# A change to a kernel

A Trainium2 kernel in Tile. Each change is traced through the code before it is run; then its result is given, and at the end why.

## The inputs

The reference program's inputs, by name, type and shape:

~~~text
L0_attn_x: float32 [2, 2048, 256]
L0_attn_ln_gamma: float32 [256]
L0_attn_ln_beta: float32 [256]
L0_attn_W_in: float32 [1024, 256]
L0_attn_conv_w: float32 [512, 1, 4]
L0_attn_conv_b: float32 [512]
L0_attn_W_out: float32 [256, 512]
L0_attn_A: float32 [16, 16]
L0_attn_Bm: float32 [16, 512]
L0_attn_Cm: float32 [16, 512]
L0_ffn_Wq: float32 [256, 512]
L0_ffn_bq: float32 [512]
L0_ffn_bn_gamma: float32 [64]
L0_ffn_bn_beta: float32 [64]
L0_ffn_sub_key0: float32 [32, 32]
L0_ffn_sub_key1: float32 [32, 32]
L0_ffn_expert_down: float32 [256, 256]
L0_ffn_expert_up: float32 [256, 256]
L1_attn_Wq: float32 [256, 256]
L1_attn_bq: float32 [256]
L1_attn_Wk: float32 [256, 256]
L1_attn_bk: float32 [256]
L1_attn_Wv: float32 [256, 256]
L1_attn_bv: float32 [256]
L1_attn_Wo: float32 [256, 256]
L1_attn_bo: float32 [256]
L1_ffn_gate_w: float32 [8, 256]
L1_ffn_gate_b: float32 [8]
L1_ffn_w1: float32 [8, 256, 1024]
L1_ffn_b1: float32 [8, 1024]
L1_ffn_w2: float32 [8, 1024, 256]
L1_ffn_b2: float32 [8, 256]
~~~

## The kernel

This version passes the check below. Parts that the changes do not touch are left out, as marked.

~~~python
from contextlib import ExitStack
import numpy as np
import concourse.bass as bass
import concourse.tile as tile
from concourse import mybir
from concourse._compat import with_exitstack
F32 = mybir.dt.float32
I32 = mybir.dt.int32
AF = mybir.ActivationFunctionType
ALU = mybir.AluOpType
AX = mybir.AxisListType
PSUM = bass.MemoryType.PSUM
DRAM = bass.MemoryType.DRAM
P = 128
B, L, D = 2, 2048, 256
T = B * L
NT = T // P
SW = 512
NST = T // SW
TPS = SW // P
SPB = L // SW
EPS = 1e-5
DI, DS, DC = 512, 16, 4
NI = DI // P
TAU = 4
NBLK = SW // TAU
PERIOD, SLOT = 68.0, 17.0
PLAN = dict(
    n2=-10, n2T=-5.5, v=-0.5, e=3, x0=2.5, c0=7, x1=10, c1=14, x2=17, c2=21,
    x3=22, c3=37, r0=9, r1=12.5, r2=16.5, r3=20, s=25, n1=8, n1T=13, z0=23,
    z1=32, z2=42, z3=48, y0=32, y1=38, y2=44, y3=50, rs=46, o0=59, o1=63.5,
    q0=31, q1=34, q2=41, q3=41, g0=51, g1=61, root0=50, root1=68, root2=85, root3=102,
    tile=57, turn=81, up=101.5, ls=145, xn1=151.5, bo=158, xn1T=156.5, gate=162, choose=171, count=185,
    place=193, sent0=198, sent1=205, sent2=206, sent3=212,
)
ZW = 2048
NPC = 2
PH, PQ, PK = 8, 64, 32
PE_N = 256
SENT = -5.0
GONE = -1e30
# ... lines 42 to 52 stand in the diff
def layers_kernel(
    ctx: ExitStack,
    tc: tile.TileContext,
    x: bass.AP,
    w_in: bass.AP,
    wx_nat: bass.AP,
    a_nat: bass.AP,
    a_tr: bass.AP,
    bm_tr: bass.AP,
    cm: bass.AP,
    w_out: bass.AP,
    wq0: bass.AP,
    key0: bass.AP,
    key1: bass.AP,
    e_down: bass.AP,
    e_up: bass.AP,
    w_rope: bass.AP,
    wv: bass.AP,
    bv: bass.AP,
    wo: bass.AP,
    bo: bass.AP,
    gate_w: bass.AP,
    gate_b: bass.AP,
    w1: bass.AP,
# ... lines 77 to 83 left out
):
    nc = tc.nc
    V, S, G, PE = nc.vector, nc.scalar, nc.gpsimd, nc.tensor
    keep = ctx.enter_context(tc.tile_pool(name="keep", bufs=1))
    dram = ctx.enter_context(tc.tile_pool(name="dram", bufs=1, space=DRAM))
# ... lines 89 to 92 left out
    pp = keep.tile([P, PP_N], F32, name="pp")
# ... lines 94 to 98 left out
    for st in range(NST):
        nc.sync.dma_start(xr[:, st * TPS:(st + 1) * TPS, :], x_t[:, st * TPS:(st + 1) * TPS, :])
        if st == 0:
            nc.sync.dma_start(pp, pp_in)
            nc.sync.dma_start(small, c_small)
    G.memset(nhalf, -0.5)
    ident = mats[:, M_ID, :]
    def col(c, n=1):
        return pp[:, c:c + n]
    buf = dram.tile([E * CAP, D], F32, name="buf")
    eout = dram.tile([E * CAP, D], F32, name="eout")
    def transposed(psum_pool, src, dc, tag="tp"):
        ps = psum_pool.tile([P, SW], F32, tag=tag, name="ps_tp")
        for k in range(TPS):
            PE.transpose(ps[:, k * P:(k + 1) * P], src[:, k, dc * P:(dc + 1) * P], ident)
        return ps
    with tc.tile_pool(name="xt", bufs=1) as xt:
        xnT1 = xt.tile([P, 2, T], F32, name="xnT1")
        with ExitStack() as c1:
            wp = c1.enter_context(tc.tile_pool(name="l0_w", bufs=1))
            w_in_sb = wp.tile([P, 2, 2 * DI], F32, name="w_in_sb")
            w_out_sb = wp.tile([P, NI, D], F32, name="w_out_sb")
            wq_sb = wp.tile([P, 2, PH * PQ], F32, name="wq_sb")
            down_sb = wp.tile([P, 2, PE_N], F32, name="down_sb")
            up_sb = wp.tile([P, 2, D], F32, name="up_sb")
            gate_sb = wp.tile([P, 2, E], F32, name="gate_sb")
            gb = wp.tile([P, E], F32, name="gb")
            bo_b = wp.tile([P, D], F32, name="bo_b")
            cpad = wp.tile([P, TAU, DI], F32, name="cpad")
            bw = wp.tile([P, 2, 32], F32, name="bw")
            lt = wp.tile([P, P], F32, name="lt")
            tt = wp.tile([DS, TAU, 32], F32, name="tt")
            pw = wp.tile([DS, 12, DS], F32, name="pw")
            dg = wp.tile([P, NPC, DC, P], F32, name="dg")
            kb = wp.tile([P, P], F32, name="kb")
            bn_a = wp.tile([P, 1], F32, name="bn_a")
            bn_b = wp.tile([P, NI], F32, name="bn_b")
            cnt = wp.tile([P, E], F32, name="cnt")
            s1 = wp.tile([P, NT], F32, name="s1")
            b1 = wp.tile([P, NT], F32, name="b1")
            s1p = wp.tile([P, NT], F32, name="s1p")
            s2 = wp.tile([P, NT], F32, name="s2")
            b2n = wp.tile([P, NT], F32, name="b2n")
            halo, carry = [], []
            for b in range(B):
                halo.append(wp.tile([P, NI, DC - 1], F32, name=f"halo{b}"))
                carry.append(wp.tile([DS, 1], F32, name=f"carry{b}"))
            with ExitStack() as c0:
                wk = c0.enter_context(tc.tile_pool(name="s_k", bufs=1))
                ps1 = c0.enter_context(tc.tile_pool(name="s_p1", bufs=1, space=PSUM))
                ps2 = c0.enter_context(tc.tile_pool(name="s_p2", bufs=2, space=PSUM))
# ... lines 150 to 167 left out
                nc.scalar.dma_start(gb, gate_b.partition_broadcast(P))
                nc.scalar.dma_start(bo_b, bo.partition_broadcast(P))
# ... lines 170 to 173 left out
                for b in range(B):
# ... lines 175 to 180 left out
                for i in range(2):
                    xg.append(wk.tile([P, TPS, D + 1], F32, name=f"xg{i}"))
# ... lines 183 to 186 left out
                def gather_rows(st):
                    ts = slice(st * TPS, (st + 1) * TPS)
# ... lines 189 to 195 left out
                    G.tensor_scalar(s1[:, ts], v, EPS, None, ALU.add)
                    G.tensor_tensor(s1[:, ts], s1[:, ts], h, ALU.pow)
                    V.scalar_tensor_tensor(b1[:, ts], m, -1.0, s1[:, ts], ALU.mult, ALU.mult)
                    for k in range(TPS):
                        t = st * TPS + k
                        S.activation(
                            xg[st % 2][:, k, 0:D], xr[:, t, :], AF.Identity, bias=b1[:, t:t + 1], scale=s1[:, t:t + 1]
                        )
                    r2 = wk.tile([P, TPS], F32, name="r2", bufs=2)
                    G.tensor_tensor(r2, v, s1[:, ts], ALU.mult)
                    G.tensor_tensor(r2, r2, s1[:, ts], ALU.mult)
                    G.tensor_scalar(r2, r2, EPS, None, ALU.add)
                    G.tensor_tensor(r2, r2, h, ALU.pow)
                    G.tensor_tensor(s2[:, ts], s1[:, ts], r2, ALU.mult)
                    G.tensor_tensor(b2n[:, ts], b1[:, ts], r2, ALU.mult)
                    G.tensor_scalar(s1p[:, ts], s1[:, ts], 1.0, None, ALU.add)
# ... lines 212 to 223 left out
                def powers():
# ... lines 225 to 228 left out
                    V.tensor_copy(id32[:, 0:DS], ident[:DS, :DS])
# ... lines 230 to 233 left out
                    for r, k in enumerate((2, 4, 6, 8)):
# ... lines 235 to 237 left out
                    V.tensor_copy(t4[:, 3, 0:DS], ident[:DS, :DS])
# ... lines 239 to 262 left out
                    for i in range(NPC):
                        for k in range(DC):
                            V.tensor_scalar(dg[:, i, k, :], ident, col(PP_CW + DC * i + k), None, ALU.mult)
                    yield
                todo = powers()
                for st in range(NST):
                    gather_rows(st)
                    for _ in range(2):
                        next(todo, None)
# ... lines 272 to 274 left out
                kt = wk.tile([P, P], F32, name="kt")
                k2 = wk.tile([P, 1], F32, name="k2")
                G.memset(kn, 0.0)
                for q, src in enumerate((key0, key1, key0, key1)):
                    nc.sync.dma_start(kn[q * PK:(q + 1) * PK, q * PK:(q + 1) * PK], src)
                V.tensor_tensor(kt, kn, kn, ALU.mult)
                V.tensor_reduce(k2, kt, AX.X, ALU.add)
                V.tensor_scalar(k2, k2, 1e-24, None, ALU.max)
                G.tensor_tensor(k2, k2, nhalf[:, 0:1], ALU.pow)
                V.tensor_scalar(kn, kn, k2, None, ALU.mult)
                ps = ps1.tile([P, SW], F32, tag="mm", name="ps_mm")
                PE.transpose(ps[:, :P], kn, ident)
                V.tensor_copy(kb, ps[:, :P])
                gm = wk.tile([P, 2, D + 1], F32, name="gm")
                V.tensor_scalar(gm[:, 0, :], psg, 1.0 / T, None, ALU.mult)
                V.tensor_scalar(gm[:, 1, P:], psh, 1.0 / T, None, ALU.mult)
                ps = ps1.tile([P, SW], F32, tag="mm", name="ps_mm")
                PE.transpose(ps[:, :P], gm[:, 0, P:D], ident)
                V.tensor_copy(gm[:, 1, 0:P], ps[:, :P])
                wgw = wk.tile([P, 2, PH * PQ], F32, name="wgw")
                for o in range(2):
# ... lines 296 to 300 left out
                    V.tensor_tensor(wgw[:, o, :], ps, wq_sb[:, o, :], ALU.mult)
                psm = ps1.tile([P, 2 * NI], F32, tag="st", name="ps_st")
                one = mats[:, M_ONE, 0:1]
                for m in range(NI):
                    ms = slice(m * P, (m + 1) * P)
                    for dc in range(2):
                        PE.matmul(
                            psm[:, m:m + 1], wq_sb[:, dc, ms], gm[:, dc, D:], start=(dc == 0), stop=(dc == 1)
                        )
                    for dc in range(2):
                        PE.matmul(
                            psm[:, NI + m:NI + m + 1], wgw[:, dc, ms], one, start=(dc == 0), stop=(dc == 1)
# ... lines 313 to 317 left out
                V.tensor_tensor(dev, mq[:, 0:NI], mq[:, 0:NI], ALU.mult)
                V.tensor_tensor(mq[:, NI:], mq[:, NI:], dev, ALU.subtract)
                V.tensor_scalar(mq[:, NI:], mq[:, NI:], 0.0, None, ALU.max)
                V.tensor_tensor(mq[:, 0:NI], mq[:, 0:NI], col(PP_BQ, NI), ALU.add)
                V.tensor_reduce(acc1[:, 0:1], mq[:, 0:NI], AX.X, ALU.add)
# ... lines 323 to 327 left out
                V.tensor_tensor(dev, dev, dev, ALU.mult)
                V.tensor_tensor(dev, dev, mq[:, NI:], ALU.add)
                V.tensor_reduce(acc1[:, 1:2], dev, AX.X, ALU.add)
# ... lines 331 to 334 left out
                V.tensor_tensor(bn_a, acc1[:, 2:3], col(PP_BNG), ALU.mult)
                V.tensor_scalar(bn_b, col(PP_BQ, NI), mean, bn_a, ALU.subtract, ALU.mult)
                V.tensor_scalar(bn_b, bn_b, col(PP_BNB), None, ALU.add)
            for n in range(E * CAP * D // (P * ZW)):
                nc.sync.dma_start(buf_z[n], zero)
            wk = c1.enter_context(tc.tile_pool(name="l0_k", bufs=1))
            ps1 = c1.enter_context(tc.tile_pool(name="l0_p1", bufs=1, space=PSUM))
            ps2 = c1.enter_context(tc.tile_pool(name="l0_p2", bufs=2, space=PSUM))
            NG16 = PH * 2
            sc2 = []
            for i in range(2):
                sc2.append(wk.tile([P, NG16, PK + 4], F32, name=f"sc{i}"))
# ... lines 347 to 349 left out
            def at(t, f, *args):
                plan.append((t, len(plan), f, args))
            def mamba(st, t0):
                b = st // SPB
                rows = xr[:, st * TPS:(st + 1) * TPS, :]
                h = {}
                def affine(dst, src, k, bias, scale):
                    t = st * TPS + k
                    S.activation(dst[:, k, :], src[:, k, :], AF.Identity, bias=bias[:, t:t + 1], scale=scale[:, t:t + 1])
                def rows_twice(k):
# ... lines 360 to 362 left out
                    affine(h["xn2"], rows, k, b2n, s2)
                def rows_twice_turned(dc):
                    h["tp"] = transposed(ps1, h["xn2"], dc)
                def rows_twice_taken(dc):
                    S.activation(
                        h["xn2T"][:, dc, :], h["tp"], AF.Identity, bias=col(PP_BETA + dc), scale=col(PP_GAMMA + dc)
                    )
                def rows_once(k):
# ... lines 371 to 373 left out
                    affine(h["xn"], rows, k, b1, s1)
                def rows_once_turned(dc):
                    h["tp"] = transposed(ps1, h["xn"], dc)
                def rows_once_taken(dc):
                    S.copy(xnTs[st][:, dc, :], h["tp"])
# ... lines 379 to 398 left out
                def x_part(m):
                    xp = h["xp", m] = wk.tile([P, DC - 1 + SW], F32, name="xp", bufs=2)
                    h["xps", m] = proj(m)
                    S.copy(xp[:, 0:DC - 1], halo[b][:, m, :])
                def x_taken(m):
                    xp = h["xp", m]
                    S.copy(xp[:, DC - 1:], h["xps", m])
                    S.copy(halo[b][:, m, :], xp[:, SW:])
# ... lines 407 to 411 left out
                def conv_pe_gate(m):
                    S.activation(h["xc"][:, m, :], h["cp", m], AF.Sigmoid, bias=col(PP_CB + m))
                def conv_pe_end(m):
                    xc = h["xc"][:, m, :]
                    V.scalar_tensor_tensor(xc, h["cp", m], col(PP_CB + m), xc, ALU.add, ALU.mult)
                def conv_dve(m, k):
                    w = PP_CW + DC * m
                    xp = h["xp", m]
                    if k == 0:
                        acc = h["acc", m] = wk.tile([P, SW], F32, name="acc", bufs=2)
                        V.tensor_scalar(acc, xp[:, DC - 1:], col(w + DC - 1), col(PP_CB + m), ALU.mult, ALU.add)
                    else:
                        acc = h["acc", m]
                        V.scalar_tensor_tensor(acc, xp[:, k - 1:k - 1 + SW], col(w + k - 1), acc, ALU.mult, ALU.add)
                def conv_dve_gate(m):
                    S.activation(h["xc"][:, m, :], h["acc", m], AF.Sigmoid)
                def conv_dve_end(m):
                    G.tensor_tensor(h["xc"][:, m, :], h["acc", m], h["xc"][:, m, :], ALU.mult)
# ... lines 430 to 450 left out
                def states():
                    hx = h["hx"]
                    ps = h["sm"] = ps1.tile([P, SW], F32, tag="sm", name="ps_s")
# ... lines 454 to 462 left out
                def z_gate(m):
                    h["sz", m] = wk.tile([P, SW], F32, name="sz", bufs=2)
                    S.activation(h["sz", m], h["zps", m], AF.Sigmoid)
# ... lines 466 to 473 left out
                def y_gate(m):
                    xc = h["xc"][:, m, :]
                    G.tensor_tensor(xc, xc, h["sz", m], ALU.mult)
                def rows_sum(k):
                    affine(rows, rows, k, b1, s1p)
                def out(n):
                    ps = h["o", n] = ps2.tile([P, 2, D], F32, tag="mm", name="ps_o")
                    for k in range(2):
                        c0 = (2 * n + k) * P
                        for m in range(NI):
                            PE.matmul(
                                ps[:, k, :], h["xc"][:, m, c0:c0 + P], w_out_sb[:, m, :],
                                start=(m == 0), stop=(m == NI - 1),
                            )
                def out_end(n):
                    V.tensor_tensor(rows[:, 2 * n:2 * n + 2, :], rows[:, 2 * n:2 * n + 2, :], h["o", n], ALU.add)
                def go(name, f, *args, add=0.0):
                    at(t0 + PLAN[name] + add, f, *args)
# ... lines 492 to 531 left out
            def experts(st, t0):
                tok = slice(st * SW, (st + 1) * SW)
                rows = xr[:, st * TPS:(st + 1) * TPS, :]
# ... lines 535 to 543 left out
                def queries_taken(m):
                    ps = h["qps", m]
                    h["sq", m] = wk.tile([P, SW], F32, name="sq", bufs=2)
                    S.activation(h["sq", m], ps, AF.Square, bias=bn_b[:, m:m + 1], scale=bn_a)
                    S.activation(h["qn"][:, m, :], ps, AF.Identity, bias=bn_b[:, m:m + 1], scale=bn_a)
                def norms(m):
                    if m == 0:
                        h["psn"] = ps1.tile([P, TPS, NG16], F32, tag="ms", name="ps_ms")
                    sq = h.pop(("sq", m))
# ... lines 553 to 569 left out
                def gelus_taken(ec):
                    S.activation(h["gl"][:, ec, :], h["gps", ec], AF.Gelu)
# ... lines 572 to 577 left out
                def cosines_end(k):
                    V.tensor_tensor(
# ... lines 580 to 582 left out
                        ALU.mult,
                    )
                def largest(k, n):
                    if n == 0:
                        h["m8"] = wk.tile([P, NG16, 8], F32, name="m8", bufs=2)
                    for g in range(4 * n, 4 * n + 4):
                        V.max(h["m8"][:, g, :], sc2[k % 2][:, g, 0:PK])
                    if n == 3:
                        V.memset(h["m8"][:, :, 4:8], SENT)
                def exponentials(k):
# ... lines 593 to 595 left out
                    S.activation(h["ex"], sc2[k % 2][:, :, 0:PK], AF.Exp)
                    S.activation(h["e8"], h["m8"][:, :, 0:4], AF.Exp)
# ... lines 598 to 603 left out
                def weights(k):
                    ex = h["ex"]
                    V.scalar_tensor_tensor(ex, h["mr"][:, :, 0:PK], GONE / 10, ex, ALU.is_lt, ALU.mult)
                    sums = wk.tile([P, NG16], F32, name="sums", bufs=2)
                    V.tensor_reduce(sums, h["e8"], AX.X, ALU.add)
# ... lines 609 to 613 left out
                    V.tensor_reduce(t1, e4[:, :, 0, 8:], AX.X, ALU.add)
                    V.tensor_tensor(t1, t1, r2[:, :, 0], ALU.mult)
                    V.tensor_reduce(h["tail"], t1, AX.X, ALU.add)
                    h["e0"] = wk.tile([P, PH, 8], F32, name="e0", bufs=2)
                    V.tensor_tensor(r2[:, :, 0], r2[:, :, 0], r2[:, :, 1], ALU.mult)
                    V.tensor_tensor(
                        h["e0"], e4[:, :, 0, 0:8], r2[:, :, 0].unsqueeze(2).to_broadcast([P, PH, 8]), ALU.mult
                    )
                def products(k, n):
                    hs = slice(n * PH // 2, (n + 1) * PH // 2)
                    prod = wk.tile([P, PH // 2, 8, PK], F32, name="prod", bufs=4)
                    V.tensor_tensor(
# ... lines 626 to 628 left out
                        ALU.mult,
# ... lines 630 to 636 left out
                def pairs_turned(k):
                    ps = h["pt", k] = ps2.tile([P, 2, P], F32, tag="q", name="ps_q")
                    for ec in range(2):
                        for n in range(2):
                            PE.matmul(
                                ps[:, ec, :], h["pf", k, 0][:, n, ec * P:(ec + 1) * P], ident,
                                start=(n == 0), stop=(n == 1),
                            )
                def pairs_end(k):
                    here = slice(k * P, (k + 1) * P)
                    if k % 2 == 0:
                        h["cT"] = wk.tile([P, 2, 2 * P], F32, name="cT", bufs=2)
                    V.tensor_tensor(h["cT"][:, :, (k % 2) * P:(k % 2 + 1) * P], h["pt", k], h["gl"][:, :, here], ALU.mult)
                def up(n):
                    ps = h["up", n] = ps2.tile([P, 2, D], F32, tag="q", name="ps_o")
                    for k in range(2):
                        for ec in range(2):
                            PE.matmul(
                                ps[:, k, :], h["cT"][:, ec, k * P:(k + 1) * P], up_sb[:, ec, :], start=(ec == 0), stop=(ec == 1)
                            )
                def up_end(n):
                    V.tensor_tensor(rows[:, 2 * n:2 * n + 2, :], rows[:, 2 * n:2 * n + 2, :], h["up", n], ALU.add)
# ... lines 659 to 661 left out
                    for k in range(2 * n, 2 * n + 2):
                        V.bn_stats(h["stats"][:, k, :], rows[:, k, :])
                        V.bn_aggr(h["lm"][:, k, :], h["stats"][:, k, :])
                def scales():
# ... lines 666 to 669 left out
                    G.tensor_tensor(ls[:, 1, :], lm[:, :, 0], ls[:, 0, :], ALU.mult)
                    G.tensor_scalar(ls[:, 1, :], ls[:, 1, :], -1.0, None, ALU.mult)
                def normalised(k):
# ... lines 673 to 675 left out
                    S.activation(
                        h["xn1"][:, k, :], rows[:, k, :], AF.Identity, bias=ls[:, 1, k:k + 1], scale=ls[:, 0, k:k + 1]
                    )
                def with_bias():
                    G.tensor_tensor(rows, rows, bo_b.unsqueeze(1).to_broadcast([P, TPS, D]), ALU.add)
                def normalised_turned(dc):
                    h["tp"] = transposed(ps1, h["xn1"], dc)
                def normalised_taken(dc):
                    S.copy(xnT1[:, dc, tok], h["tp"])
                def gates():
                    h["pg"] = ps1.tile([P, TPS, E], F32, tag="ms", name="ps_ms")
                    for k in range(TPS):
                        c0 = st * SW + k * P
                        for dc in range(2):
                            PE.matmul(
                                h["pg"][:, k, :], xnT1[:, dc, c0:c0 + P], gate_sb[:, dc, :],
# ... lines 692 to 697 left out
                def chosen():
# ... lines 699 to 703 left out
                    V.tensor_reduce(r1, lg, AX.X, ALU.max)
                    V.tensor_tensor(el, lg, over_e(r1), ALU.subtract)
                    V.tensor_tensor(oh, lg, over_e(r1), ALU.is_equal)
                    V.tensor_tensor(oh, oh, over_t(small[:, 0:E]), ALU.mult)
                    V.tensor_reduce(r1, oh, AX.X, ALU.max)
                    V.tensor_tensor(oh, oh, over_e(r1), ALU.is_equal)
                def chosen_exp():
                    S.activation(h["el"], h["el"], AF.Exp)
                def counted():
                    pc = h["pc"] = ps1.tile([P, 2, TPS, E], F32, tag="ms", name="ps_ms")
                    oh_f = h["oh"].rearrange("p k e -> p (k e)")
                    for n, m in enumerate((M_TRI, M_ONE)):
                        PE.matmul(pc[:, n].rearrange("p k e -> p (k e)"), mats[:, m, :], oh_f, start=True, stop=True)
                def placed(n):
                    pc, oh = h["pc"], h["oh"]
                    if n == 0:
                        tp = h["tp"] = wk.tile([P, TPS], F32, name="tp")
                        V.tensor_reduce(tp, h["el"], AX.X, ALU.add)
# ... lines 722 to 731 left out
                    V.tensor_tensor(kp, kp, oh, ALU.mult)
                    V.tensor_tensor(base, base, over_t(small[:, E:2 * E]), ALU.add)
                    V.tensor_tensor(base, base, kp, ALU.mult)
                    kept = wk.tile([P, TPS], F32, name="kept")
                    slot = wk.tile([P, TPS], F32, name="slot")
                    V.tensor_reduce(kept, kp, AX.X, ALU.add)
                    V.tensor_reduce(slot, base, AX.X, ALU.add)
                    ts = slice(st * TPS, (st + 1) * TPS)
                    V.tensor_tensor(gscale[:, ts], tp, kept, ALU.mult)
                    V.tensor_copy(slot_g[:, ts], slot)
                    V.tensor_scalar(kept, kept, -1e6, 1e6, ALU.mult, ALU.add)
# ... lines 743 to 750 left out
                def go(name, f, *args, add=0.0):
                    at(t0 + PLAN[name] + add, f, *args)
# ... lines 753 to 756 left out
                go("q3", norms_end, add=6)
# ... lines 758 to 760 left out
                for k in range(TPS):
# ... lines 762 to 765 left out
                    for n in range(4):
                        go("tile", largest, k, n, add=t + 0.8 + 0.7 * n)
# ... lines 768 to 776 left out
                    t = SLOT * 2 * n
                    go("up", up, n, add=t)
                    go("up", up_end, n, add=t + 2.5)
                go("ls", scales)
                for k in range(TPS):
                    go("xn1", normalised, k, add=0.5 * k)
                go("bo", with_bias)
                for dc in range(2):
                    go("xn1T", normalised_turned, dc, add=2 * dc)
                    go("xn1T", normalised_taken, dc, add=2 * dc + 1)
                go("gate", gates)
                go("choose", chosen)
                go("choose", chosen_exp, add=3)
                go("count", counted)
                go("place", placed, 0)
                go("place", placed, 1, add=3)
                for k in range(TPS):
                    go(f"sent{k}", sent, k)
            for st in range(NST):
                mamba(st, st * PERIOD)
                experts(st, st * PERIOD)
            ET = mybir.EngineType
            with tc.manual_schedule(engines={ET.PE, ET.DVE, ET.Activation, ET.Pool}):
                for t, n, f, args in sorted(plan, key=lambda p: p[:2]):
# ... lines 801 to 810 stand in the diff
            wo_sb = wp.tile([P, NG, D], F32, name="wo_sb")
            bv_b = wp.tile([P, D], F32, name="bv_b")
            nc.sync.dma_start(
# ... lines 814 to 855 stand in the diff
                if (i, o) == (0, 0):
                    rope["tab"] = wk.tile([P, 3, SW], F32, name="tab")
                    nc.sync.dma_start(rope["tab"], c_tab[c])
                tab = rope["tab"]
                ps = bank([P, SW])
                for dc in range(2):
                    PE.matmul(ps, wr_sb[:, dc, 2 * i + o, :], xnT1[:, dc, tok], start=(dc == 0), stop=(dc == 1))
                bias = col(PP_RB + 2 * i + o)
                both = ps.unsqueeze(1).to_broadcast([P, 2, SW])
                if o == 0:
                    rope["rot"] = wk.tile([P, 2, SW], F32, name="rot", bufs=2)
                    V.scalar_tensor_tensor(rope["rot"], both, bias, tab[:, 0:2, :], ALU.add, ALU.mult)
                else:
                    rot = rope["rot"]
                    t2 = wk.tile([P, 2, SW], F32, name="t2")
                    V.scalar_tensor_tensor(t2, both, bias, tab[:, 1:3, :], ALU.add, ALU.mult)
                    G.tensor_tensor(rot, rot, t2, ALU.subtract)
                    nc.sync.dma_start(qk_d[b, i].rearrange("z p l -> p z l")[:, :, here], rot)
            def fetch(u, c0, c1):
# ... lines 875 to 881 stand in the diff
            def values(b, g, c):
                ps = bank([P, TPS, P])
                for k in range(TPS):
                    c0 = b * L + c * SW + k * P
                    for dc in range(2):
                        PE.matmul(
                            ps[:, k, :], xnT1[:, dc, c0:c0 + P], wv_sb[:, dc, g * P:(g + 1) * P],
                            start=(dc == 0), stop=(dc == 1),
                        )
                va_h = va[b, g][:, :, 0:8 * (HD + 1)].rearrange("p k (h c) -> p k h c", c=HD + 1)
                V.tensor_tensor(
                    va_h[:, c * TPS:(c + 1) * TPS, :, 0:HD],
                    ps.rearrange("p k (h d) -> p k h d", d=HD),
                    bv_b[:, g * P:(g + 1) * P].rearrange("p (h d) -> p h d", d=HD)
                    .unsqueeze(1).to_broadcast([P, TPS, 8, HD]),
# ... lines 897 to 972 stand in the diff
            def divided(u, qb):
                b, g, z = units[u]
                if z == 0 and qb == 0:
                    ctx_sb[b, g] = wk.tile([P, NKT, 2, 4 * HD], F32, name="ctx_sb")
                a = av_sb.pop((u, qb))
                ps = bank([P, TPS, 4, 32])
                for k in range(TPS):
                    PE.transpose(ps[:, k].rearrange("p j r -> p (j r)"), a[:, k * P:(k + 1) * P], ident)
                rd = wk.tile([P, TPS, 4], F32, name="rd", bufs=2)
                V.reciprocal(rd, ps[:, :, :, HD])
                V.tensor_tensor(
                    ctx_sb[b, g][:, qb * TPS:(qb + 1) * TPS, z, :].rearrange("p k (j d) -> p k j d", d=HD),
                    ps[:, :, :, 0:HD],
                    rd.unsqueeze(3).to_broadcast([P, TPS, 4, HD]),
                    ALU.mult,
                )
            def turned(u, qb):
                b, g, z = units[u]
                ps = bank([P, SW])
                for k in range(TPS):
                    PE.transpose(
                        ps[:, k * P:(k + 1) * P],
                        ctx_sb[b, g][:, qb * TPS + k].rearrange("p z d -> p (z d)"), ident,
                    )
                cT[u, qb] = wk.tile([P, SW], F32, name="cT")
                S.copy(cT[u, qb], ps)
            def added(u, qb, h):
                b, g, z = units[u]
                t0 = b * NKT + qb * TPS + 2 * h
                ps = bank([P, 2, D])
                for k in range(2):
                    PE.matmul(
                        ps[:, k, :], cT[u, qb][:, (2 * h + k) * P:(2 * h + k + 1) * P], wo_sb[:, g, :],
                        start=True, stop=True,
                    )
                V.tensor_tensor(xr[:, t0:t0 + 2, :], xr[:, t0:t0 + 2, :], ps, ALU.add)
# ... lines 1009 to 1061 stand in the diff
        wp = c4.enter_context(tc.tile_pool(name="e_w", bufs=2))
        wk = c4.enter_context(tc.tile_pool(name="e_k", bufs=2))
        ps2 = c4.enter_context(tc.tile_pool(name="e_p", bufs=2, space=PSUM))
        HC = CAP // 2
        b2_b = wp.tile([P, E, D], F32, name="b2_b", bufs=1)
        nc.scalar.dma_start(b2_b.rearrange("p e d -> p (e d)"), b2.rearrange("e d -> (e d)").partition_broadcast(P))
        for e in range(E):
            xe = wk.tile([P, NC, D], F32, name="xe")
            nc.sync.dma_start(xe, buf[e * CAP:(e + 1) * CAP, :].rearrange("(c p) d -> p c d", p=P))
            w1_sb = wp.tile([P, 2, FF], F32, name="w1_sb")
            w2_sb = wp.tile([P, NF, D], F32, name="w2_sb")
            nc.sync.dma_start(w1_sb, w1[e].rearrange("(c p) f -> p c f", p=P))
            nc.sync.dma_start(w2_sb, w2[e].rearrange("(c p) d -> p c d", p=P))
            xeT = wk.tile([P, 2, CAP], F32, name="xeT")
            for dc in range(2):
                for c0, n in ((0, 4), (4, 1)):
                    ps = ps2.tile([P, SW], F32, tag="tp", name="ps_tp")
                    for k in range(n):
                        PE.transpose(ps[:, k * P:(k + 1) * P], xe[:, c0 + k, dc * P:(dc + 1) * P], ident)
                    V.tensor_copy(xeT[:, dc, c0 * P:(c0 + n) * P], ps[:, :n * P])
            hT = wk.tile([P, NF, CAP], F32, name="hT")
            for f in range(NF):
                ps = ps2.tile([P, 2, SW], F32, tag="h", name="ps_h")
                for hf in range(2):
                    for dc in range(2):
# ... lines 1087 to 1090 left out
                S.activation(
                    hT[:, f, :].rearrange("p (h n) -> p h n", h=2), ps[:, :, :HC], AF.Relu,
                    bias=col(PP_B1 + e * NF + f),
# ... lines 1094 to 1103 left out
        for t in range(NT):
# ... lines 1105 to 1109 left out
            V.scalar_tensor_tensor(xr[:, t, :], gt, gscale[:, t:t + 1], xr[:, t, :], ALU.mult, ALU.add)
            if t % TPS == TPS - 1:
                nc.sync.dma_start(out_t[:, t - TPS + 1:t + 1, :], xr[:, t - TPS + 1:t + 1, :])
def _constants():
    f = np.float32
    eye = np.eye(P, dtype=f)
    i = np.arange(P)
    mats = np.zeros((P, 6, P), f)
# ... lines 1118 to 1120 left out
    mats[:, M_MASK] = np.where(i[None, :] > i[:, None], f(MASKED), f(0.0))
    mats[:, M_AVG] = (i[:, None] % PQ == i[None, :] % PQ).astype(f) / f(2 * NI)
    mats[:, M_SEL, 0:4] = (i[:, None] // PK == np.arange(4)[None, :]).astype(f)
    small = np.zeros((P, 20), f)
    small[:, 0:E] = E - np.arange(E)
    small[:, E:2 * E] = CAP * np.arange(E)
    freq = np.power(f(10000.0), (f(-2.0) * np.arange(D // 2, dtype=f) / f(D)).astype(f)).astype(f)
    ang = np.arange(L, dtype=f)[:, None] * freq[None, :]
    tab = np.zeros((SPB, P, 3, SW), f)
    for n, fn in enumerate((np.cos, np.sin, np.cos)):
        tab[:, :, n, :] = fn(ang).astype(f).T.reshape(P, SPB, SW).transpose(1, 0, 2)
    return mats, small, tab
def _by_unit(a):
    a = a.reshape(a.shape[:-1] + (2, NG, 4 * HD))
    return np.swapaxes(a, -3, -2).reshape(a.shape[:-3] + (D,))
def _layout(i):
    f = np.float32
    mats, small, tab = _constants()
    pp = np.zeros((P, PP_N), f)
    pp[:, PP_GAMMA:PP_GAMMA + 2] = i["L0_attn_ln_gamma"].reshape(2, P).T
    pp[:, PP_BETA:PP_BETA + 2] = i["L0_attn_ln_beta"].reshape(2, P).T
    pp[:, PP_CW:PP_CW + NI * DC] = i["L0_attn_conv_w"].reshape(NI, P, DC).transpose(1, 0, 2).reshape(P, NI * DC)
    pp[:, PP_CB:PP_CB + NI] = i["L0_attn_conv_b"].reshape(NI, P).T
    pp[:, PP_BQ:PP_BQ + NI] = i["L0_ffn_bq"].reshape(NI, P).T
    pp[:, PP_BNG] = np.tile(i["L0_ffn_bn_gamma"], 2)
    pp[:, PP_BNB] = np.tile(i["L0_ffn_bn_beta"], 2)
    rope_w, n = [], 0
    for name, w, b in (("q", "L1_attn_Wq", "L1_attn_bq"), ("k", "L1_attn_Wk", "L1_attn_bk")):
        for o in range(2):
# ... lines 1150 to 1157 stand in the diff
        w_in=i["L0_attn_W_in"].T,
        wx_nat=i["L0_attn_W_in"][:DI],
        a_nat=i["L0_attn_A"],
        a_tr=i["L0_attn_A"].T,
        bm_tr=i["L0_attn_Bm"].T,
        cm=i["L0_attn_Cm"],
        w_out=i["L0_attn_W_out"].T,
        wq0=i["L0_ffn_Wq"],
        key0=i["L0_ffn_sub_key0"],
        key1=i["L0_ffn_sub_key1"],
        e_down=i["L0_ffn_expert_down"].T,
        e_up=i["L0_ffn_expert_up"],
        w_rope=np.concatenate(rope_w, axis=1),
        wv=_by_unit(i["L1_attn_Wv"]),
        bv=_by_unit(i["L1_attn_bv"]),
        wo=_by_unit(i["L1_attn_Wo"].T).T,
        bo=i["L1_attn_bo"],
        gate_w=i["L1_ffn_gate_w"].T,
        gate_b=i["L1_ffn_gate_b"],
        w1=i["L1_ffn_w1"],
        w2=i["L1_ffn_w2"],
        b2=i["L1_ffn_b2"],
        pp_in=pp,
        c_mats=mats,
# ... lines 1182 to 1184 left out
def kernel(**inputs):
# ... lines 1186 to 1188 left out
    arrays, args = {}, {}
    for name, a in _layout({k: np.asarray(v) for k, v in inputs.items()}).items():
        a = np.ascontiguousarray(a)
        arrays[f"in_{name}"] = a
        args[name] = nc.dram_tensor(f"in_{name}", a.shape, mybir.dt.from_np(a.dtype), kind="ExternalInput").ap()
    args["out"] = nc.dram_tensor("out_x", (B, L, D), F32, kind="ExternalOutput").ap()
    with tile.TileContext(nc) as tc:
        layers_kernel(tc, **args)
    r = run_bass_kernel_spmd(nc, [arrays], core_ids=[0])
    return r.results[0]["out_x"]
~~~

## The check

Each version is built for the chip and then run in the instruction-level simulator with its race detector on. The run must end, and the outputs must be finite and agree with the reference within bounds. A version can fail by a data race, a semaphore race, a deadlock, NaN or inf, wrong values, a read of memory that it has not written, or a refusal by the build. The simulator fills memory that was never written with NaN and refuses most reads of bytes that still belong to an earlier tile. Tile gives a tile its slot at its first write; tiles of one tag take their slots in the order in which the code first writes them, while other ready work may be reordered; a deadlock over slots is found when the kernel is built.

## Change 1, to the kernel above

~~~diff
--- before.py
+++ after.py
@@ -42,11 +42,11 @@
 AH, HD = 16, 16
 NG = 2
 MASKED = -1e30
-LEAD = 19
+LEAD = 20
 E, FF, CAP = 8, 1024, 640
 NF = FF // P
 NC = CAP // P
-PP_GAMMA, PP_BETA, PP_CW, PP_CB, PP_BQ, PP_BNG, PP_BNB, PP_RB, PP_QROW, PP_KROW, PP_B1 = 0, 2, 4, 20, 24, 28, 29, 30, 34, 35, 36
+PP_GAMMA, PP_BETA, PP_CW, PP_CB, PP_BQ, PP_BNG, PP_BNB, PP_RB, PP_QROW, PP_B1 = 0, 2, 4, 20, 24, 28, 29, 30, 34, 38
 PP_N = PP_B1 + E * NF
 M_ID, M_TRI, M_ONE, M_MASK, M_AVG, M_SEL = range(6)
 @with_exitstack
@@ -801,10 +801,8 @@
                     f(*args)
         with ExitStack() as c3:
             wp = c3.enter_context(tc.tile_pool(name="a_w", bufs=1))
-            qk = c3.enter_context(tc.tile_pool(name="a_qk", bufs=3))
             wk = c3.enter_context(tc.tile_pool(name="a_k", bufs=1))
-            ps_s = c3.enter_context(tc.tile_pool(name="a_s", bufs=2, space=PSUM))
-            ps_m = c3.enter_context(tc.tile_pool(name="a_m", bufs=3, space=PSUM))
+            ps_m = c3.enter_context(tc.tile_pool(name="a_m", bufs=7, space=PSUM))
             ps1 = c3.enter_context(tc.tile_pool(name="a_1", bufs=1, space=PSUM))
             wr_sb = wp.tile([P, 2, 4, P], F32, name="wr_sb")
             wv_sb = wp.tile([P, 2, D], F32, name="wv_sb")
@@ -814,42 +812,44 @@
                 wr_sb.rearrange("p c k m -> p c (k m)"), w_rope.rearrange("(c p) m -> p c m", p=P)
             )
             nc.sync.dma_start(wv_sb, wv.rearrange("(c p) m -> p c m", p=P))
+            nc.sync.dma_start(bv_b, bv.partition_broadcast(P))
             nc.sync.dma_start(wo_sb, wo.rearrange("(g p) m -> p g m", p=P))
-            nc.sync.dma_start(bv_b, bv.partition_broadcast(P))
             NKT = L // P
             VW = 8 * (HD + 1) + 15
-            mpads = []
-            for i in range(2):
-                mpads.append(wp.tile([P, TPS, P], F32, name=f"mpad{i}"))
-                G.memset(mpads[i], 0.0)
+            units = [(b, g, z) for b in range(B) for g in range(NG) for z in range(2)]
+            NU = len(units)
+            scores_of = [(qb, kt) for qb in range(SPB) for kt in range(TPS * (qb + 1))]
+            SPU = len(scores_of)
+            n_all = NU * SPU
+            largest_of = [None] * SPU
+            for qb, n in enumerate((1, 17, 21, 29)):
+                for r in range(TPS - 1):
+                    largest_of[n + r] = (TPS * qb + TPS - 2 - r, qb)
+            rest = iter(
+                [(TPS * qb + r, kc) for qb in range(SPB) for r in range(TPS) for kc in range(qb + (r == TPS - 1))]
+            )
+            largest_of = [c or next(rest) for c in largest_of]
+            qT, kT, mx, left, av, pt = {}, {}, {}, {}, {}, {}
+            av_sb, ctx_sb, cT, rope = {}, {}, {}, {}
+            def bank(shape):
+                return ps_m.tile(shape, F32, tag="p1", name="ps_p1")
+            qk_d = dram.tile([B, 2, 2, P, L], F32, name="qk_d")
+            held = [[wp.tile([P, L], F32, name=f"{rows}{n}") for rows in ("qT", "kT")] for n in range(3)]
+            def prepared(n):
+                G.memset(held[n][0], 0.0)
+                G.memset(held[n][1], 1.0)
+            def cleared(u):
+                G.memset(held[u % 3][0], 0.0)
+            prepared(0)
+            mpads = [wp.tile([P, P], F32, name=f"mpad{i}") for i in range(2)]
+            for m in mpads:
+                G.memset(m, 0.0)
             mask_w = wp.tile([P, SW], F32, name="mask_w")
             G.memset(mask_w, 0.0)
             G.tensor_copy(mask_w[:, SW - P:], mats[:, M_MASK, :])
-            units = [(b, g, z) for b in range(B) for g in range(NG) for z in range(2)]
-            largest_of = [
-                (u, qt, kc) for u in range(len(units)) for qt in range(NKT) for kc in range(qt // TPS + 1)
-            ]
-            scores_of = [
-                (u, qb, kt) for u in range(len(units)) for qb in range(SPB) for kt in range(TPS * (qb + 1))
-            ]
-            SPU = len(scores_of) // len(units)
-            qT, kT, va, mx, av, pt = {}, {}, {}, {}, {}, {}
-            ctx_sb, av_sb, cT = {}, {}, {}
-            def bank(shape):
-                return ps_m.tile(shape, F32, tag="p1", name="ps_p1")
-            qk_d = dram.tile([B, 2, 2, P, L], F32, name="qk_d")
-            held = [[], []]
-            for n in range(3):
-                for i, (rows, row) in enumerate((("qT", None), ("kT", PP_KROW))):
-                    t = qk.tile([P, L], F32, name=f"{rows}{n}", bufs=1)
-                    G.memset(t, 0.0)
-                    if row is not None:
-                        V.tensor_scalar(t, t, col(row), None, ALU.add)
-                    held[i].append(t)
-            def begin_unit(b, g):
-                va[b, g] = qk.tile([P, NKT, VW], F32, tag="va", name="va", bufs=2)
-                G.memset(va[b, g], 1.0)
-            rope = {}
+            vas = [wp.tile([P, NKT, VW], F32, name=f"va{i}") for i in range(2)]
+            G.memset(vas[0], 1.0)
+            va = {(b, g): vas[(b * NG + g) % 2] for b in range(B) for g in range(NG)}
             def project(b, c, i, o):
                 here = slice(c * SW, (c + 1) * SW)
                 tok = slice(b * L + c * SW, b * L + (c + 1) * SW)
@@ -875,7 +875,7 @@
                 b, g, z = units[u]
                 here = slice(c0 * SW, c1 * SW)
                 for i, d in enumerate((qT, kT)):
-                    d[u] = held[i][u % 3]
+                    d[u] = held[u % 3][i]
                     for j in range(4):
                         r = (4 * g + j) * HD
                         nc.sync.dma_start(d[u][32 * j:32 * j + HD, here], qk_d[b, i, z, r:r + HD, here])
@@ -897,76 +897,68 @@
                     ALU.add,
                 )
             def largest(n, j):
-                u, qt, kc = largest_of[n]
+                u, (qt, kc) = n // SPU, largest_of[n % SPU]
                 nk = qt // TPS + 1
                 if (u, qt) not in mx:
-                    mx[u, qt] = wk.tile([P, 4, SPB], F32, name="mx", bufs=3)
+                    mx[u, qt] = wk.tile([P, 4, SPB], F32, name="mx", bufs=12)
+                    left[u, qt] = 4 * nk
                 w = SW if kc < nk - 1 else (qt % TPS + 1) * P
                 r = slice(32 * j, 32 * j + 32)
                 ps = bank([P, SW])
                 PE.matmul(
                     ps[:, :w], qT[u][r, qt * P:(qt + 1) * P], kT[u][r, kc * SW:kc * SW + w], start=True, stop=True
                 )
-                return ps, w
-            def reduced(n, j, ps, w):
-                u, qt, kc = largest_of[n]
                 to = mx[u, qt][:, j, kc:kc + 1]
-                if kc == qt // TPS:
+                if kc == nk - 1:
                     V.tensor_tensor_reduce(
                         out=ps[:, :w], in0=ps[:, :w], in1=mask_w[:, SW - w:], scale=1.0, scalar=2 * MASKED,
                         op0=ALU.add, op1=ALU.max, accum_out=to,
                     )
                 else:
                     V.tensor_reduce(to, ps[:, :w], AX.X, ALU.max)
-            def row_done(n):
-                u, qt, kc = largest_of[n]
-                if kc == qt // TPS:
-                    m = mpads[(u * SPB + qt // TPS) % 2]
-                    V.tensor_reduce(
-                        m[:, qt % TPS].rearrange("p (j r) -> p j r", r=32)[:, :, HD],
-                        mx.pop((u, qt))[:, :, :kc + 1], AX.X, ALU.max, negate=True,
-                    )
+                left[u, qt] -= 1
+                if not left[u, qt]:
+                    m = mpads[(u * SPB + qt // TPS) % 2].rearrange("p (j r) -> p j r", r=32)
+                    V.tensor_reduce(m[:, :, HD + qt % TPS], mx.pop((u, qt))[:, :, :nk], AX.X, ALU.max, negate=True)
             def into_queries(u, qb):
-                m = mpads[(u * SPB + qb) % 2]
                 ps = bank([P, SW])
+                PE.transpose(ps[:, 0:P], mpads[(u * SPB + qb) % 2], ident)
                 for k in range(TPS):
-                    PE.transpose(ps[:, k * P:(k + 1) * P], m[:, k, :], ident)
-                here = slice(qb * SW, (qb + 1) * SW)
-                V.scalar_tensor_tensor(qT[u][:, here], qT[u][:, here], col(PP_QROW), ps, ALU.mult, ALU.add)
-            def scores(n, jj):
-                u, qb, kt = scores_of[n]
+                    c0 = qb * SW + k * P
+                    to = qT[u][:, c0:c0 + P]
+                    V.scalar_tensor_tensor(to, ps[:, 0:P], col(PP_QROW + k), to, ALU.mult, ALU.add)
+            def scores(n, j):
+                u, (qb, kt) = n // SPU, scores_of[n % SPU]
                 c0 = max(0, kt - TPS * qb) * P
-                ps = ps_s.tile([P, 2, SW], F32, tag="s", name="ps_s")
-                for i in range(2):
-                    r = slice(32 * (2 * jj + i), 32 * (2 * jj + i) + 32)
-                    PE.matmul(
-                        ps[:, i, c0:], kT[u][r, kt * P:(kt + 1) * P], qT[u][r, qb * SW + c0:(qb + 1) * SW],
-                        start=True, stop=True,
-                    )
-                return ps
-            def exps(n, jj, ps):
-                u, qb, kt = scores_of[n]
-                c0 = max(0, kt - TPS * qb) * P
-                p = pt[n, jj] = wk.tile([P, 2, SW], F32, name="pt", bufs=4)
-                S.activation(p[:, :, c0:], ps[:, :, c0:], AF.Exp, scale=HD ** -0.5)
+                ps = bank([P, SW])
+                r = slice(32 * j, 32 * j + 32)
+                PE.matmul(
+                    ps[:, c0:], kT[u][r, kt * P:(kt + 1) * P], qT[u][r, qb * SW + c0:(qb + 1) * SW],
+                    start=True, stop=True,
+                )
+                p = pt[n, j] = wk.tile([P, SW], F32, name="pt", bufs=8)
+                S.activation(p[:, c0:], ps[:, c0:], AF.Exp, scale=HD ** -0.5)
                 if kt >= TPS * qb:
                     G.affine_select(
-                        out=p[:, :, c0:c0 + P], in_=p[:, :, c0:c0 + P], pattern=[[0, 2], [1, P]],
+                        out=p[:, c0:c0 + P], in_=p[:, c0:c0 + P], pattern=[[1, P]],
                         compare_op=ALU.is_ge, fill=0.0, base=0, channel_multiplier=-1,
                     )
-            def weighted(n):
-                u, qb, kt = scores_of[n]
+            def weighted(n, half):
+                u, (qb, kt) = n // SPU, scores_of[n % SPU]
                 b, g, z = units[u]
-                c0 = max(0, kt - TPS * qb) * P
-                if kt == 0:
+                lo = max(half * SW // 2, (kt - TPS * qb) * P)
+                hi = (half + 1) * SW // 2
+                if kt == half == 0:
                     av[u, qb] = ps1.tile([P, SW], F32, tag="av", name="ps_av")
                 for j in range(4):
                     v0 = (4 * z + j) * (HD + 1)
-                    PE.matmul(
-                        av[u, qb][32 * j:32 * j + 32, c0:], va[b, g][:, kt, v0:v0 + 32], pt[n, j // 2][:, j % 2, c0:],
-                        start=(kt == 0), stop=(kt == TPS * (qb + 1) - 1),
-                    )
-                del pt[n, 0], pt[n, 1]
+                    if lo < hi:
+                        PE.matmul(
+                            av[u, qb][32 * j:32 * j + 32, lo:hi], va[b, g][:, kt, v0:v0 + 32], pt[n, j][:, lo:hi],
+                            start=(kt == half == 0), stop=(kt == TPS * qb + 2 * half + 1), skip_group_check=True,
+                        )
+                    if half:
+                        del pt[n, j]
             def taken(u, qb):
                 av_sb[u, qb] = wk.tile([P, SW], F32, name="av_sb", bufs=2)
                 S.copy(av_sb[u, qb], av.pop((u, qb)))
@@ -1009,53 +1001,51 @@
             more = {}
             def after(step, f, *args):
                 more.setdefault(step, []).append((f, args))
-            n_all = len(scores_of)
-            for b in range(B):
+            first = -LEAD - 1
+            for c, step in enumerate((first, first + 1, first + 5, first + 15)):
+                for i in range(2):
+                    for o in range(2):
+                        after(step, project, 0, c, i, o)
+                after(step, fetch, 0, c, c + 1)
+                after(step + 2, values, 0, 0, c)
+            for n in (1, 2):
+                after(first + 6 + 2 * n, prepared, n)
+            after(first + 12, G.memset, vas[1], 1.0)
+            n = iter((3, 7, 12, 16, 22, 26, 28, 31, 38, 42, 46, 54, 58, 63, 72, 93))
+            for c in range(SPB):
+                for i in range(2):
+                    for o in range(2):
+                        after(next(n), project, 1, c, i, o)
+            for u in range(NU):
+                n0 = u * SPU
+                if u >= 3:
+                    after(n0 - 2 * SPU + 9, cleared, u)
+                if u:
+                    after(max(n0 - SPU - LEAD + 16, 0) if u < 3 else n0 - 2 * SPU + 16, fetch, u, 0, SPB)
+                for qb in range(SPB):
+                    end = n0 + TPS * (qb + 1) * (qb + 2) // 2
+                    after(n0 + (-16, 2, 4, 22)[qb], into_queries, u, qb)
+                    after(end, taken, u, qb)
+                    after(n0 + (8, 15, 29, 41)[qb], divided, u, qb)
+                    if units[u][2] == 1:
+                        after(n0 + (10, 21, 33, 42)[qb], turned, u, qb)
+                        after(n0 + (11, 23, 36, 43)[qb], added, u, qb, 0)
+                        after(n0 + (13, 25, 37, 48)[qb], added, u, qb, 1)
+            for k in range(1, B * NG):
                 for c in range(SPB):
-                    parts = [(project, b, c, i, o) for i in range(2) for o in range(2)]
-                    if b == 0:
-                        step = -LEAD + (0, 2, 6, 14)[c]
-                        for f, *args in parts + [(fetch, 0, c, c + 1)]:
-                            after(step - 1, f, *args)
-                    else:
-                        for m, (f, *args) in enumerate(parts):
-                            after(16 + 24 * c + 6 * m, f, *args)
-            for u in range(1, len(units)):
-                after(max((u - 1) * SPU - LEAD + 16, 0), fetch, u, 0, SPB)
-            for k, (b, g) in enumerate([(b, g) for b in range(B) for g in range(NG)]):
-                more.setdefault(2 * SPU * k - SPU + 1 if k else -LEAD - 1, []).append((begin_unit, (b, g)))
-                for c in range(SPB):
-                    after(2 * SPU * k - SPU + 6 + 8 * c if k else -LEAD + (0, 2, 6, 14)[c] - 1, values, b, g, c)
-            n = 0
-            for u in range(len(units)):
-                for qb in range(SPB):
-                    n += TPS * (qb + 1)
-                    after(n - LEAD, into_queries, u, qb)
-                    after(n, taken, u, qb)
-                    after(n + 1, divided, u, qb)
-                    if units[u][2] == 1:
-                        after(n + 3, turned, u, qb)
-                        after(n + 5, added, u, qb, 0)
-                        after(n + 6, added, u, qb, 1)
-            with tc.manual_schedule(engines={mybir.EngineType.PE}):
-                for f, args in more.pop(-LEAD - 1):
-                    f(*args)
-                for n in range(-LEAD, n_all + 8):
-                    s, q = 0 <= n < n_all, n + LEAD < n_all
-                    for jj in range(2):
-                        ps = scores(n, jj) if s and jj == 0 else None
-                        ms = [(j, *largest(n + LEAD, j)) for j in (2 - 2 * jj, 3 - 2 * jj)] if q else []
-                        if s and jj == 1:
-                            ps = scores(n, jj)
-                        for j, p, w in ms:
-                            reduced(n + LEAD, j, p, w)
-                        if s:
-                            exps(n, jj, ps)
-                        if jj == 0 and 0 < n <= n_all:
-                            weighted(n - 1)
-                    if q:
-                        row_done(n + LEAD)
-                    for f, args in more.pop(n, ()):
+                    after((k - 1) * 2 * SPU + (21, 22, 42, 62)[c], values, k // NG, k % NG, c)
+            ET = mybir.EngineType
+            with tc.manual_schedule(engines={ET.PE, ET.DVE, ET.Activation, ET.Pool}):
+                for n in range(first, n_all + 10):
+                    for what in ("s3", "q0", "s1", "q2", "w0", "s2", "q1", "s0", "q3", "w1"):
+                        j = int(what[1])
+                        if what[0] == "s" and 0 <= n < n_all:
+                            scores(n, j)
+                        if what[0] == "q" and 0 <= n + LEAD < n_all:
+                            largest(n + LEAD, j)
+                        if what[0] == "w" and 0 < n <= n_all:
+                            weighted(n - 1, j)
+                    for f, args in sorted(more.pop(n, ()), key=lambda m: m[0] is not taken):
                         f(*args)
                 assert not more and not pt and not av
     with ExitStack() as c4:
@@ -1150,8 +1140,8 @@
             rope_w.append(i[w][:, o::2])
             pp[:, PP_RB + n] = i[b][o::2]
             n += 1
-    pp[:, PP_QROW] = np.arange(P) % 32 != HD
-    pp[:, PP_KROW] = np.arange(P) % 32 == HD
+    for k in range(TPS):
+        pp[:, PP_QROW + k] = np.arange(P) % 32 == HD + k
     pp[:, PP_B1:] = i["L1_ffn_b1"].reshape(E, NF, P).transpose(2, 0, 1).reshape(P, E * NF)
     return dict(
         x=i["L0_attn_x"],
~~~

### Trace

1. Hunks in order.
   - LEAD goes 19 → 20. PP_KROW is dropped, PP_QROW spans 34..37, PP_B1 is 38.
   - Pools: `a_qk` and `a_s` go, and `a_m` has 7 bufs next to `a_1` with 1.
   - The `bv_b` DMA moves. New `scores_of` and `largest_of` hold one unit each. `held`, `prepared`, `cleared`, `mpads` [P,P] and `vas` are new or reshaped.
   - `fetch` indexes `held[u % 3][i]`.
   - `largest` absorbs the reductions, with `mx` at 12 bufs and a count in `left`.
   - `into_queries` does one transpose and four DVE ops. `scores` uses one bank per j, with `pt` at 8 bufs.
   - `weighted` is split in column halves. The step tables and the manual schedule (now four engines) are rewritten.
   - `_layout` fills four QROW columns.

2. Columns. PP_RB covers 30..33, QROW 34..37, and `pp[:, PP_B1:]` has E*NF = 64 columns from 38. No overlap. The only printed use of PP_KROW was the removed block.

3. PSUM. Every `bank` shape ([P,512], [P,4,128], [P,4,4,32], [P,2,256]) is 2048 bytes, so 7 + 1 = 8 banks, exactly the eight the Trainium skill's PSUM page gives.

4. SBUF. `held` is still 6 × 8 KiB, `va` still 2 × 9664 bytes, `pt` 8 × 2 KiB against 4 × 4 KiB. `mpads` shrink from 4 KiB to 1 KiB, and `mx` gains 9 × 64 data bytes. The stage shrinks on net.

5. Does `largest_of` name each pair once? The fixed places are 1..3 → (2,0),(1,0),(0,0); 17..19 → (6,1),(5,1),(4,1); 21..23 → (10,2),(9,2),(8,2); 29..31 → (14,3),(13,3),(12,3). `rest` yields 4·qb + 1 per qb, that is 1+5+9+13 = 28, and 28+12 = 40 = SPU. Filling gives 0 → (3,0); 4..8 → qt 4..7 with kc 0, then (7,1); 9..16 the first eight of qb 2; 20 → (11,2); 24..28 → (12,0),(12,1),(12,2),(13,0),(13,1); 32..39 → (13,2),(14,0..2),(15,0..3). Entries are non-empty tuples, so `c or next(rest)` never replaces one, (0,0) included.

6. Is each max complete before it is used? `left` starts at 4·nk, so the final reduce comes after all j and kc, whatever the order; (13,3) at 30 before (13,2) at 32 is covered. Blocks end at indices 3, 19, 23 and 39, so at steps n0-17, n0-1, n0+3, n0+19. `into_queries` comes at n0-16, +2, +4, +22. Scores of blocks start at n0, +4, +12, +24. Each is in order.

7. Can an mpad be overwritten before its transpose is traced? Pad 0: qb 0 is read at n0-16, and qb 2 first writes at index 20, step n0. It is read at n0+4, and the next unit's qb 0 writes from n0+20. Pad 1: the previous unit's qb 3 is read at n0-18, qb 1 writes from index 8 (n0-12), it is read at n0+2, and qb 3 writes from index 31 (n0+11). All four columns per head are rewritten each time.

8. Arithmetic of the extra rows. Transposed, row 32j+16+k is minus the max of tile k. `ps[:, 0:P]` times `col(PP_QROW + k)` plus `to` writes it only in tile k's columns. kT rows 16..31 hold 1.0 from `prepared`, and the other three QROW rows are zero in that tile, so exactly one -max is added. While `largest` runs, those q rows are 0 and contribute nothing. The operands are one PSUM tensor, a pointer scalar and one SBUF tensor, which is within the one-PSUM-input limit.

9. Reuse of `held`. For u=3 `cleared` is at 49 and the fetch at 56, while unit 0's last score is at 39. For u=4 these are 89 and 96, against unit 1's 79, and the last batch-1 projection is at 93, so qk_d is complete. Unit 7 keeps the same offsets. For u=1 the fetch is at 0 and its maxima begin at 20; for u=2, 36 and 60. `prepared(1)` and `prepared(2)` are at -13 and -11. The memset precedes each fetch, and kT's ones rows are never fetched over.

10. First chunks. Projection and fetch are at -21, -20, -16, -6. Index 0 runs at -20, qt 4 at -16, qt 8 at -11, qt 12 at step 4. Values follow at -19, -18, -14, -4, before their first weighted use. A producer is traced before each reader.

11. `vas`. Group 1 writes vas[1] at 21, 22, 42, 62 after its memset at -9. Group 2 rewrites vas[0] at 101 and later, and unit 1's last weighted product is at 80. Group 3 starts at 181 after 160. The separator ones are outside `0:HD`, and the widest read ends at 119+32 = 151 = VW.

12. Does the split accumulation lose data? At kt=0, half 0, each j has start=True on quadrant j, columns 0:256. The Trainium skill's PSUM page says the clear spans the whole bank on those quadrants, so half 1 at kt=0 with start=False finds clear bits and overwrites 256:512. No later matmul in that tile starts again, so half 0's sums are kept. The last kt is 4qb+1 for half 0 (lo 128) and 4qb+3 for half 1 (lo 384), matching `stop`. At kt=4qb+2, half 0 has lo = hi = 256 and is skipped by `lo < hi`. `skip_group_check=True` is how the shared group passes the group check. Each j writes its own quadrant with full 128-row K, so no row tiles meet; `scores` and `largest` now give each row tile its own bank.

13. Slots. `pt`: before w1 of step n, four old and four new tiles are live, 8 of 8. The next s3 follows w1, which is the last reader of the old ones. Reads start at lo ≥ c0, inside the bytes exp wrote. `mx`: at most 7 live (qt 4,5,6,8,9,10,11); even in rotation, the twelfth earlier tile is finished. Each bank tile is consumed inside its own function.

14. Tails. `taken` is at 4, 12, 24, 40, sorted first and after w1 of the last kt; the next `av` comes one step later. `divided` 8, 15, 29, 41; `turned` 10, 21, 33, 42; `added` finishes at 13, 25, 37, 48. Single-slot `cT` is free each time, and the next `ctx_sb` at n0+48 follows 42. The last key is n_all+8, inside `n_all + 10`, and the lowest is -21 = `first`. The iterator has 16 steps for 16 projections. The assert holds.

15. Races. The four engines follow the traced order and the DMAs go through tracked tiles. The `affine_select` pattern `[[1, P]]` keeps q ≥ k as before.

16. Forecast: no step leads to a failure. The riskiest access is half 1's first matmul without start; it is closed by the bank-wide clear of half 0's start, traced before it in w0. The residual doubt is the handling of that shared group and the tight `pt` ring. A pass is expected.

Verdict before the run: it passes the check (chance of passing: 87 in 100).

### Result

The version passed the check. It also gave the right result on a Trainium2 chip.

## Why change 1 passed

A near version produced NaN or inf:

~~~text
NonfiniteError: qk_d_5876 has 8192 nan elements, 25%
~~~

From that version to this one:

~~~diff
--- before.py
+++ after.py
@@ -1022,5 +1022,5 @@
                     after(n0 - 2 * SPU + 9, cleared, u)
                 if u:
-                    after(max(n0 - SPU - LEAD + 16, 0) if u < 3 else n0 - 2 * SPU + 10, fetch, u, 0, SPB)
+                    after(max(n0 - SPU - LEAD + 16, 0) if u < 3 else n0 - 2 * SPU + 16, fetch, u, 0, SPB)
                 for qb in range(SPB):
                     end = n0 + TPS * (qb + 1) * (qb + 2) // 2
~~~

One place to break is the DRAM tensor `qk_d` between `project` and `fetch`. Batch 1's projections are spread over the steps `iter((3, 7, ..., 72, 93))`. `qk_d[1, 1]` gets its last 512 columns only when `project(1, 3, 1, 1)` runs at step 93. Unit 4 is the first of batch 1 (n0 = 160). `n0 - 2 * SPU + 16` puts its `fetch` at 96, three steps later, so the tracked tile makes the read wait for the write.

The near version has `+ 10`, so that fetch is traced at 90. Tile can only order a read behind a write that has already been traced, so the read meets DRAM never written, which the simulator fills with NaN. The message fits. One fetch DMA takes `HD` = 16 rows by 2048 columns, 32768 elements, and the missing chunk is 16 × 512 = 8192, 25%. The message names only `qk_d`; that the reader is unit 4's kT fetch is likely, from the steps. Unit 3 reads batch 0, and unit 5 would fetch at 130, so both are safe with either offset.

The deciding rule comes from the code's step table together with the checker's NaN fill.

The trace in hindsight. The forecast was right. Step 9 decided it: fetch of unit 4 at 96 against "the last batch-1 projection is at 93", the pair that the near version reverses with 90. Recounted against the code, step 2 has a false sentence, without effect on the forecast: it calls the removed block the only printed use of PP_KROW, but `_layout` also assigned `pp[:, PP_KROW]`, a line that the diff removes as well. The pass settles two doubts: that `skip_group_check=True` lets the two halves share a group, which step 12 assumed, and that the `pt` ring of 8 and the `mx` ring of 12 do not deadlock, where step 13 stated the rotation claim without working it out. The chip's right result supports the reading of the bank-wide clear in step 12.

To carry over. When a hand-written step table moves a fetch from a DRAM scratch tensor, compute for each unit the step of the last write to every chunk it reads, here 93 against 96 for the first unit of the second batch, and check that the write is traced first.
